# A change to a kernel

A Trainium2 kernel in raw Bass. Each change is traced through the code before it is run; then its result is given, and at the end why.

## The inputs

The reference program's inputs, by name, type and shape:

~~~text
x: float32 [64, 256, 512]
ctx_768: float32 [64, 256, 384]
L0_xattn_W_text: float32 [512, 512]
L0_xattn_b_text: float32 [512]
L0_xattn_W_audio: float32 [384, 512]
L0_xattn_b_audio: float32 [512]
L0_xattn_W_out: float32 [512, 512]
L0_xattn_b_out: float32 [512]
L0_xattn_g1: float32 [512]
L0_xattn_beta1: float32 [512]
L0_xattn_g2: float32 [512]
L0_xattn_beta2: float32 [512]
L0_xattn_g_out: float32 [512]
L0_xattn_beta_out: float32 [512]
~~~

## The kernel

This version passes the check below. Parts that the changes do not touch are left out, as marked.

~~~python
from contextlib import ExitStack
import numpy as np
import concourse.bass as bass
from concourse import mybir
F32 = mybir.dt.float32
F32R = mybir.dt.float32r
ALU = mybir.AluOpType
ACT = mybir.ActivationFunctionType
AX_X = mybir.AxisListType.X
P = 128
EPS = 1e-5
def cross_attention_kernel(nc, x_rows, xT, c_rows, cT, w_text, b_text, w_audio, b_audio, w_out, b_out,
                           g1, beta1, g2, beta2, g_out, beta_out, out):
    N, T, D = x_rows.shape[0], x_rows.shape[2], x_rows.shape[3]
    DC = c_rows.shape[3]
    H = w_text.shape[1]
    NB = 2
    LT = ST = T // NB
    L = S = LT * P
    DT, CT, HT = D // P, DC // P, H // P
    assert D == H == 4 * P and LT == ST == 2 and T == HT == DT and NB * L == 512 and N >= 6 and N % 2 == 0
    SCALE = float(1.0 / np.sqrt(np.float32(H)))
    with ExitStack() as stack:
        def sb(name, shape, dt=F32):
            return stack.enter_context(nc.sbuf_tensor(name, shape, dt))
        def bank(name):
            return stack.enter_context(nc.psum_tensor(name, [P, 512], F32))
        def sem(name):
            return stack.enter_context(nc.semaphore(name))
        ident = sb("ident", [P, P])
        neg_half, neg_one = sb("neg_half", [P, T]), sb("neg_one", [P, 1])
# ... lines 32 to 41 left out
        g1_col, beta1_col = sb("g1_col", [P, HT]), sb("beta1_col", [P, HT])
        g2_col, beta2_col = sb("g2_col", [P, HT]), sb("beta2_col", [P, HT])
        xT_in, cT_in = sb("xT_in", [P, DT, T * P]), sb("cT_in", [P, CT, T * P])
        c_kept = sb("c_kept", [P, T, DC])
        c_hi, c_lo = sb("c_hi", [P, T, DC], F32R), sb("c_lo", [P, T, DC], F32R)
        y_rows = [sb(f"y_rows{n}", [P, T, H]) for n in range(2)]
        xT_hi, xT_lo = sb("xT_hi", [P, DT, T * P], F32R), sb("xT_lo", [P, DT, T * P], F32R)
# ... lines 49 to 53 left out
        probs = sb("probs", [P, T, S])
        pT_hi, pT_lo = sb("pT_hi", [P, NB, ST * L], F32R), sb("pT_lo", [P, NB, ST * L], F32R)
        pcT_hi, pcT_lo = sb("pcT_hi", [P, CT, T * P], F32R), sb("pcT_lo", [P, CT, T * P], F32R)
        k_ssq, q_ssq = sb("k_ssq", [P, T]), sb("q_ssq", [P, T])
        k_ve, q_ve = sb("k_ve", [P, T]), sb("q_ve", [P, T])
        k_rs, q_rs = sb("k_rs", [P, T]), sb("q_rs", [P, T])
        y_bn, y_mv = sb("y_bn", [P, T, 6]), sb("y_mv", [P, T, 2])
        y_sc = sb("y_sc", [P, T, 3])
        row_max, neg_max = sb("row_max", [P, T]), sb("neg_max", [P, T])
        row_sum, row_inv = sb("row_sum", [P, T]), sb("row_inv", [P, T])
        wide = [bank(f"wide{t}") for t in range(T)]
        turn = [bank(f"turn{n}") for n in range(2)]
        score = [bank(f"score{b}") for b in range(NB)]
        wa_stage, wt_stage, wo_stage, waT_stage = k_cols, q_cols, y_rows[1], y_rows[0]
        wa_loaded, wo_loaded, wt_loaded = sem("wa_loaded"), sem("wo_loaded"), sem("wt_loaded")
        columns_loaded, rows_loaded = sem("columns_loaded"), sem("rows_loaded")
        x_loaded, c_loaded = sem("x_loaded"), sem("c_loaded")
        xT_loaded, cT_loaded = sem("xT_loaded"), sem("cT_loaded")
        stored = [sem(f"stored{t}") for t in range(T)]
        passed = sem("passed")
# ... lines 74 to 77 left out
        wt_hi_made, wt_split = sem("wt_hi_made"), sem("wt_split")
# ... lines 79 to 81 left out
        wao_done, wao_hi_made, wao_split = sem("wao_done"), sem("wao_hi_made"), sem("wao_split")
        bao_done, bao_made = sem("bao_done"), sem("bao_made")
        k_done, q_done, out_done = sem("k_done"), sem("q_done"), sem("out_done")
        k_sum_turned, q_sum_turned, pT_done = sem("k_sum_turned"), sem("q_sum_turned"), sem("pT_done")
        k_rs_spread, q_rs_spread = sem("k_rs_spread"), sem("q_rs_spread")
        score_done, pc_done = sem("score_done"), sem("pc_done")
        xT_hi_made, cT_hi_made = sem("xT_hi_made"), sem("cT_hi_made")
        k_centred, k_squared = sem("k_centred"), sem("k_squared")
        q_centred, q_squared, y_normed = sem("q_centred"), sem("q_squared"), sem("y_normed")
        kT_hi_made, qT_hi_made = sem("kT_hi_made"), sem("qT_hi_made")
        probs_made, pT_hi_made, pc_hi_made = sem("probs_made"), sem("pT_hi_made"), sem("pc_hi_made")
        xT_split, cT_split, pT_split, pc_split = sem("xT_split"), sem("cT_split"), sem("pT_split"), sem("pc_split")
        k_added, k_summed, k_ssq_made = sem("k_added"), sem("k_summed"), sem("k_ssq_made")
        q_added, q_summed, q_ssq_made = sem("q_added"), sem("q_summed"), sem("q_ssq_made")
        k_normed, q_normed = sem("k_normed"), sem("q_normed")
        kT_split, qT_split = sem("kT_split"), sem("qT_split")
        y_summed, y_stats, y_moments = sem("y_summed"), sem("y_stats"), sem("y_moments")
        max_made, neg_max_made, sums_inverted = sem("max_made"), sem("neg_max_made"), sem("sums_inverted")
        k_paired, q_paired = sem("k_paired"), sem("q_paired")
        k_var, q_var, y_var = sem("k_var"), sem("q_var"), sem("y_var")
        k_rstd, q_rstd, y_rstd = sem("k_rstd"), sem("q_rstd"), sem("y_rstd")
        y_scales = sem("y_scales")
        c_hi_made, c_split, x_biased = sem("c_hi_made"), sem("c_split"), sem("x_biased")
# ... lines 105 to 107 left out
        def wait(eng, semaphore, value):
            if not isinstance(value, int) or value > 0:
                eng.wait_ge(semaphore, value)
        def wait_apart(eng, semaphore, value):
            if not isinstance(value, int) or value > 0:
                eng.wait_ge(semaphore, value)
                eng.sem_inc(passed, 1)
# ... lines 115 to 124 left out
        def _(sp):
            def load_cT(i):
                sp.dma_start(cT_in[:], cT[i]).then_inc(cT_loaded, 16)
            def load_xT(i):
                sp.dma_start(xT_in[:], xT[i]).then_inc(xT_loaded, 16)
            def load_c(i):
                sp.dma_start(c_kept[:], c_rows[i]).then_inc(c_loaded, 16)
            def load_x(i, odd, t):
                sp.dma_start(y_rows[odd][:, t, :], x_rows[i, :, t, :]).then_inc(x_loaded, 16)
            sp.dma_start(wa_stage[:, 0:CT, :], w_audio.rearrange("(t p) h -> p t h", p=P)).then_inc(wa_loaded, 16)
            load_cT(0)
            columns = [(ba_col, b_audio), (bt_col, b_text), (g1_col, g1), (beta1_col, beta1),
# ... lines 137 to 146 left out
            def store_y(j, odd, t):
                wait_apart(sp, y_ready, T * j + t + 1)
                sp.dma_start(out[j, :, t, :], y_rows[odd][:, t, :]).then_inc(stored[t], 16)
            def step(i, odd, first=False, last=False):
                if not isinstance(i, int) or i >= 2:
                    store_y(i - 2, odd, 2)
                    store_y(i - 2, odd, 3)
                if not first:
                    wait_apart(sp, c_split, T * i)
                load_c(i)
                if not last:
                    wait_apart(sp, cT_split, CT * (i + 1))
                    load_cT(i + 1)
                if first:
                    wait_apart(sp, xT_split, DT)
                    load_xT(1)
                    sp.wait_ge(wao_done, CT)
                elif isinstance(i, int) and i == 1:
                    sp.wait_ge(bao_done, 1)
                for t in range(T):
                    if not isinstance(i, int) or i >= 2:
                        wait_apart(sp, stored[t], 16 * (i - 1))
                    load_x(i, odd, t)
                if not first and not last:
                    wait_apart(sp, xT_split, DT * (i + 1))
                    load_xT(i + 1)
                if not first:
                    store_y(i - 1, 1 - odd, 0)
                    store_y(i - 1, 1 - odd, 1)
            run_steps(sp, step)
            store_y(N - 2, 0, 2)
            store_y(N - 2, 0, 3)
            for t, by, count in ((0, 1, 1), (2, 1, 2), (1, 0, 1), (3, 1, 3)):
                sp.wait_ge(last_ready[by], count)
                sp.dma_start(out[N - 1, :, t, :], y_rows[1][:, t, :]).then_inc(stored[t], 16)
            for t in range(T):
                sp.wait_ge(stored[t], 16 * N)
        @block.tensor
        def _(pe):
# ... lines 186 to 194 left out
            def transposes(to, blocks):
                for m, b in enumerate(blocks):
                    done = nc.tensor.transpose(to[:, m * P:(m + 1) * P], b, ident[:])
                return done
# ... lines 199 to 205 left out
            def project_q(i, h):
                pe.wait_ge(k_centred, HT * i + h + 1)
                cols = slice(h * P, (h + 1) * P)
                terms = [(wt_hi[:, d, cols], wt_lo[:, d, cols], xT_hi[:, d, :], xT_lo[:, d, :]) for d in range(DT)]
                product(wide[h][:], terms, xT_split if h == 0 else None, DT * i).then_inc(q_done, 1)
            def turn_sum(i, to, summed, turned):
                pe.wait_ge(summed, i + 1)
                transposes(to, [square_sum[:, t * P:(t + 1) * P] for t in range(T)]).then_inc(turned, 1)
            def spread_rs(i, to, rs, rstd, spread):
                pe.wait_ge(rstd, i + 1)
                transposes(to, [rs[:, t:t + 1].broadcast_to([P, P]) for t in range(T)]).then_inc(spread, 1)
            def turn_p(j, b):
                pe.wait_ge(probs_made, T * j + LT * (b + 1))
                transposes(turn[b], [probs[:, LT * b + l, s * P:(s + 1) * P] for s in range(ST) for l in range(LT)]
                           ).then_inc(pT_done, 1)
            def scores(i, b, l):
                at = LT * b + l
# ... lines 223 to 250 left out
            def output(j, t):
                for d in range(CT):
                    output_part(j, t, d)
# ... lines 254 to 275 left out
            pe.wait_ge(wa_split, CT)
            def step(i, odd, first=False, last=False):
                j = i - 1
                project_k(i, 0)
                if not first:
                    turn_p(j, 0)
                project_k(i, 1)
                if not first:
                    turn_p(j, 1)
                project_k(i, 2)
                project_k(i, 3)
                if first:
                    pe.wait_ge(wt_split, DT)
                project_q(i, 0)
                if not first:
                    pe.wait_ge(pT_split, NB * j + 1)
                turn_sum(i, turn[0], k_summed, k_sum_turned)
                project_q(i, 1)
                spread_rs(i, turn[0], k_rs, k_rstd, k_rs_spread)
                project_q(i, 2)
                project_q(i, 3)
                if first:
                    fold_weights(0)
                else:
# ... lines 300 to 332 left out
            pe.wait_ge(q_centred, HT * N)
            output(N - 2, T - 1)
            turn_p(N - 1, 1)
            for b in range(NB):
                for d in range(CT):
                    if b == 0 and d == 2:
                        pe.wait_ge(pT_split, NB * (N - 1) + 1)
                    probs_context(N - 1, d, range(b, b + 1))
            for t in range(T):
                output(N - 1, t)
        @block.scalar
        def _(act):
            def xT_high(i, d):
                act.wait_ge(xT_loaded, 16 * (i + 1))
                wait(act, q_done, T * i)
                nc.scalar.copy(xT_hi[:, d, :], xT_in[:, d, :]).then_inc(xT_hi_made, 1)
            def cT_high(i, d):
                act.wait_ge(cT_loaded, 16 * (i + 1))
                wait(act, k_done, T * i)
                nc.scalar.copy(cT_hi[:, d, :], cT_in[:, d, :]).then_inc(cT_hi_made, 1)
            def pT_high(j, b):
                act.wait_ge(pT_done, NB * j + b + 1)
                wait(act, pc_done, CT * j)
                nc.scalar.copy(pT_hi[:, b, :], turn[b][:]).then_inc(pT_hi_made, 1)
            def pc_high(j, d):
                act.wait_ge(pc_done, CT * j + d + 1)
                wait(act, out_done, T * j)
                of = (score[0], score[1], turn[0])[d]
                nc.scalar.copy(pcT_hi[:, d, :], of[:]).then_inc(pc_hi_made, 1)
# ... lines 362 to 365 left out
            def k_centre(i, h):
                wait(act, kT_split, HT * (i - 1) + h + 1)
                wait(act, q_summed, i)
                centre(k_cols, h, bac_col, k_done, i, k_centred, k_squared)
            def q_centre(i, h):
                wait(act, qT_split, HT * (i - 1) + h + 1)
                act.wait_ge(k_summed, i + 1)
                centre(q_cols, h, btc_col, q_done, i, q_centred, q_squared)
            def k_high(i, h):
                act.wait_ge(k_normed, HT * i + h + 1)
                nc.scalar.activation(kT_hi[:, h, :], k_cols[:, h, :], ACT.Identity,
                                     bias=beta2_col[:, h:h + 1]).then_inc(kT_hi_made, 1)
            def q_high(i, h):
                act.wait_ge(q_normed, HT * i + h + 1)
                nc.scalar.activation(qT_hi[:, h, :], q_cols[:, h, :], ACT.Identity,
                                     bias=beta1_col[:, h:h + 1]).then_inc(qT_hi_made, 1)
            def y_norm(j, odd, t):
                act.wait_ge(y_scales, T * j + t + 1)
                nc.scalar.activation(y_rows[odd][:, t, :], y_rows[odd][:, t, :], ACT.Identity,
                                     scale=y_sc[:, t, 0:1], bias=y_sc[:, t, 1:2]).then_inc(y_normed, 1)
            def exponentials(i, b):
# ... lines 387 to 389 left out
                for l in range(LT):
                    at = LT * b + l
                    nc.scalar.activation(probs[:, at, :], score[b][:, l * S:(l + 1) * S], ACT.Exp,
                                         scale=SCALE, bias=neg_max[:, at:at + 1],
                                         accum_out=row_sum[:, at:at + 1]).then_inc(probs_made, 1)
            def wao_high(d):
                act.wait_ge(wao_done, d + 1)
                nc.scalar.copy(wao_hi[:, d, :], wide[d][:]).then_inc(wao_hi_made, 1)
# ... lines 398 to 411 left out
            waT_copy(3)
            act.wait_ge(wa_split, CT)
            act.wait_ge(b_centred, 2)
            def step(i, odd, first=False, last=False):
                j = i - 1
                if not first:
                    pT_high(j, 0)
                k_centre(i, 0)
                if not isinstance(i, int) or i >= 2:
                    y_norm(i - 2, odd, 2)
                if not first:
                    pT_high(j, 1)
                xT_high(i, 0)
                k_centre(i, 1)
                k_centre(i, 2)
                xT_high(i, 1)
                xT_high(i, 2)
                if not isinstance(i, int) or i >= 2:
                    y_norm(i - 2, odd, 3)
                xT_high(i, 3)
                k_centre(i, 3)
                if first:
                    act.wait_ge(wt_split, DT)
                q_centre(i, 0)
                q_centre(i, 1)
                k_high(i, 0)
                k_high(i, 1)
                q_centre(i, 2)
                k_high(i, 2)
                k_high(i, 3)
                q_centre(i, 3)
                if first:
                    wao_high(0)
                    wao_high(1)
                else:
                    for d in range(CT):
                        pc_high(j, d)
                for h in range(HT):
                    q_high(i, h)
                if first:
                    wao_high(2)
                if not last:
                    cT_high(i + 1, 0)
                    cT_high(i + 1, 1)
                    cT_high(i + 1, 2)
                if not first:
                    y_norm(j, 1 - odd, 0)
                exponentials(i, 0)
                if not first:
                    y_norm(j, 1 - odd, 1)
                exponentials(i, 1)
            run_steps(act, step)
            for b in range(NB):
                pT_high(N - 1, b)
            y_norm(N - 2, 0, 2)
            for d in range(CT):
                pc_high(N - 1, d)
            y_norm(N - 2, 0, 3)
# ... lines 470 to 472 left out
        def _(dve):
            def low(to, whole, hi):
                return nc.vector.tensor_tensor(to, whole, hi.bitcast(F32), ALU.subtract)
            def xT_low(i, d):
                dve.wait_ge(xT_hi_made, DT * i + d + 1)
                low(xT_lo[:, d, :], xT_in[:, d, :], xT_hi[:, d, :]).then_inc(xT_split, 1)
            def cT_low(i, d):
                dve.wait_ge(cT_hi_made, CT * i + d + 1)
                low(cT_lo[:, d, :], cT_in[:, d, :], cT_hi[:, d, :]).then_inc(cT_split, 1)
            def pT_low(j, b):
                dve.wait_ge(pT_hi_made, NB * j + b + 1)
                low(pT_lo[:, b, :], turn[b][:], pT_hi[:, b, :]).then_inc(pT_split, 1)
            def pc_low(j, d):
                dve.wait_ge(pc_hi_made, CT * j + d + 1)
                of = (score[0], score[1], turn[0])[d]
                low(pcT_lo[:, d, :], of[:], pcT_hi[:, d, :]).then_inc(pc_split, 1)
            def add_square(i, paired, squared, added):
                dve.wait_ge(paired, i + 1)
                dve.wait_ge(squared, HT * i + 3)
                nc.vector.tensor_tensor(squares[:, 2, :], squares[:, 0, :], squares[:, 2, :],
                                        ALU.add).then_inc(added, 1)
            def sum_squares(i, squared, added, summed, sum_turned, before):
                wait(dve, sum_turned, before)
                dve.wait_ge(added, i + 1)
                dve.wait_ge(squared, HT * (i + 1))
                nc.vector.tensor_tensor(square_sum[:], squares[:, 2, :], squares[:, 3, :],
                                        ALU.add).then_inc(summed, 1)
            def sum_rows(i, of, turned, ssq, made):
                dve.wait_ge(turned, i + 1)
                nc.vector.reduce_sum(ssq[:], of[:].rearrange("p (t f) -> p t f", t=T), AX_X).then_inc(made, 1)
# ... lines 503 to 513 left out
            def k_norm(i, h):
                norm(i, h, turn[0], k_cols, g2_col, k_centred, k_rs_spread, k_normed)
            def q_norm(i, h):
                norm(i, h, turn[1], q_cols, g1_col, q_centred, q_rs_spread, q_normed)
            def k_low(i, h):
                shifted_low(i, h, kT_lo, kT_hi, k_cols, beta2_col, kT_hi_made, kT_split)
# ... lines 520 to 528 left out
            def y_stat(j, odd, t):
                dve.wait_ge(y_summed, T * j + t + 1)
                nc.vector.bn_stats(y_bn[:, t, :], y_rows[odd][:, t, :]).then_inc(y_stats, 1)
            def y_moment(j, t):
                wait_apart(dve, y_stats, T * j + t + 1)
                nc.vector.bn_aggr(y_mv[:, t, :], y_bn[:, t, :]).then_inc(y_moments, 1)
            def maxima(i, b):
                tiles = slice(LT * b, LT * (b + 1))
                dve.wait_ge(score_done, NB * i + b + 1)
                nc.vector.reduce_max(row_max[:, tiles], score[b][:].rearrange("p (l s) -> p l s", l=LT),
                                     AX_X).then_inc(max_made, 1)
                dve.wait_ge(max_made, NB * i + b + 1)
                nc.vector.tensor_scalar(neg_max[:, tiles], row_max[:, tiles], -SCALE, None,
                                        ALU.mult).then_inc(neg_max_made, 1)
            def invert_sums(j):
                dve.wait_ge(probs_made, T * (j + 1))
                nc.vector.reciprocal(row_inv[:], row_sum[:]).then_inc(sums_inverted, 1)
            def finish_last(t):
                rows = y_rows[1][:, t, :]
                dve.wait_ge(y_normed, T * (N - 1) + t + 1)
                nc.vector.tensor_tensor(rows, rows, go_row[:], ALU.mult).then_inc(last_scaled[1], 1)
                dve.wait_ge(last_scaled[1], max(t, 1))
                nc.vector.tensor_tensor(rows, rows, betao_row[:], ALU.add).then_inc(last_ready[1], 1)
# ... lines 552 to 578 left out
            dve.wait_ge(b_mean_made, 1)
            for n, (to, of) in enumerate(((bac_col, ba_col), (btc_col, bt_col))):
                nc.vector.tensor_scalar(to[:], of[:], b_mean[:, n:n + 1], None, ALU.add).then_inc(b_centred, 1)
            dve.wait_ge(wt_loaded, 16)
            weights_means(wt_stage, DT, wt_mean, wt_summed, wt_mean_made)
            def step(i, odd, first=False, last=False):
                j = i - 1
                if not first:
                    invert_sums(j)
                    pT_low(j, 0)
                    pT_low(j, 1)
                xT_low(i, 0)
                if first:
                    for d in range(DT):
                        weights_low(wt_lo, wt_hi, wt_stage, d, wt_mean, wt_hi_made, wt_split)
                xT_low(i, 1)
                xT_low(i, 2)
                add_square(i, k_paired, k_squared, k_added)
                xT_low(i, 3)
                sum_squares(i, k_squared, k_added, k_summed, q_sum_turned, i)
                sum_rows(i, turn[0], k_sum_turned, k_ssq, k_ssq_made)
                k_norm(i, 0)
                k_norm(i, 1)
                k_low(i, 0)
                k_norm(i, 2)
                k_norm(i, 3)
                k_low(i, 1)
                add_square(i, q_paired, q_squared, q_added)
                k_low(i, 2)
                sum_squares(i, q_squared, q_added, q_summed, k_sum_turned, i + 1)
                k_low(i, 3)
                if not first:
                    pc_low(j, 0)
                sum_rows(i, turn[1], q_sum_turned, q_ssq, q_ssq_made)
                if not first:
                    pc_low(j, 1)
                    pc_low(j, 2)
# ... lines 616 to 631 left out
                    y_sum(j, 1 - odd, 1)
                if not last:
                    cT_low(i + 1, 0)
                if not first:
                    y_stat(j, 1 - odd, 0)
                    y_stat(j, 1 - odd, 1)
                    y_moment(j, 0)
                if not last:
                    cT_low(i + 1, 1)
                if not first:
                    y_moment(j, 1)
                    y_sum(j, 1 - odd, 2)
                    if not last:
                        y_sum(j, 1 - odd, 3)
                if not last:
                    cT_low(i + 1, 2)
                maxima(i, 0)
                maxima(i, 1)
                if not first:
                    y_stat(j, 1 - odd, 2)
                    if not last:
                        y_stat(j, 1 - odd, 3)
                    y_moment(j, 2)
                    if not last:
                        y_moment(j, 3)
            run_steps(dve, step)
# ... lines 658 to 673 left out
                finish_last(t)
        @block.gpsimd
        def _(pool):
            def scales(i, t, moments, mv, sc, var, rstd, made):
                at = T * i + t + 1
                wait_apart(pool, moments, at)
                nc.gpsimd.tensor_scalar(sc[:, t, 2:3], mv[:, t, 1:2], EPS, 1.0, ALU.add, ALU.mult).then_inc(var, 1)
                pool.wait_ge(var, at)
                nc.gpsimd.tensor_tensor(sc[:, t, 0:1], sc[:, t, 2:3], neg_half[:, 0:1], ALU.pow).then_inc(rstd, 1)
                wait_apart(pool, rstd, at)
                nc.gpsimd.tensor_scalar(sc[:, t, 1:2], mv[:, t, 0:1], sc[:, t, 0:1], neg_one[:, 0:1],
                                        ALU.mult, ALU.mult).then_inc(made, 1)
            def pair_squares(i, squared, paired):
                pool.wait_ge(squared, HT * i + 2)
                nc.gpsimd.tensor_tensor(squares[:, 0, :], squares[:, 0, :], squares[:, 1, :],
                                        ALU.add).then_inc(paired, 1)
            def row_rstd(i, ssq_made, ssq, ve, rs, var, rstd):
                wait_apart(pool, ssq_made, i + 1)
                nc.gpsimd.tensor_scalar(ve[:], ssq[:], 1.0 / H, EPS, ALU.mult, ALU.add).then_inc(var, 1)
                pool.wait_ge(var, i + 1)
                nc.gpsimd.tensor_tensor(rs[:], ve[:], neg_half[:], ALU.pow).then_inc(rstd, 1)
            def y_scale(j, t):
                scales(j, t, y_moments, y_mv, y_sc, y_var, y_rstd, y_scales)
            def split_c(i, t):
                if t == 0:
                    wait_apart(pool, c_loaded, 16 * (i + 1))
                    wait_apart(pool, pc_done, CT * i)
                nc.gpsimd.tensor_scalar(c_hi[:, t, :], c_kept[:, t, :], 1.0, 1.0, ALU.mult,
                                        ALU.mult).then_inc(c_hi_made, 1)
                pool.wait_ge(c_hi_made, T * i + t + 1)
                nc.gpsimd.tensor_tensor(c_lo[:, t, :], c_kept[:, t, :], c_hi[:, t, :].bitcast(F32),
                                        ALU.subtract).then_inc(c_split, 1)
            def bias_x(i, odd):
                wait_apart(pool, x_loaded, 16 * T * (i + 1))
                wait_apart(pool, x_biased, 16 * i)
                nc.gpsimd.dma_start(y_rows[odd][:], bao_row[:].rearrange("p (o h) -> p o h", o=1).broadcast_to([P, T, H]),
                                    accum_op=ALU.add).then_inc(x_biased, 16)
# ... lines 711 to 726 left out
            nc.gpsimd.affine_select(out=ident[:], in_=ident[:], compare_op=ALU.not_equal, fill=1.0, base=0,
                                    pattern=[[-1, P]], channel_multiplier=1).then_inc(ident_made, 1)
            nc.gpsimd.memset(ones[:], 1.0).then_inc(ident_made, 1)
            pool.wait_ge(wt_mean_made, 1)
            for d in range(DT):
                nc.gpsimd.tensor_scalar(wt_hi[:, d, :], wt_stage[:, d, :], wt_mean[:, d:d + 1], 1.0, ALU.add,
                                        ALU.mult).then_inc(wt_hi_made, 1)
            def step(i, odd, first=False, last=False):
                j = i - 1
                pair_squares(i, k_squared, k_paired)
                if not isinstance(i, int) or i >= 2:
                    finish_y(i - 2, odd, 2)
                    finish_y(i - 2, odd, 3)
                row_rstd(i, k_ssq_made, k_ssq, k_ve, k_rs, k_var, k_rstd)
                if not first:
                    bias_x(i, odd)
                pair_squares(i, q_squared, q_paired)
                row_rstd(i, q_ssq_made, q_ssq, q_ve, q_rs, q_var, q_rstd)
                if first:
                    pool.wait_ge(bao_made, 1)
                    pool.wait_ge(wao_done, CT)
                    bias_x(i, odd)
                for t in range(T):
                    split_c(i, t)
                if not first:
                    y_scale(j, 0)
                    y_scale(j, 1)
                    finish_y(j, 1 - odd, 0)
                    y_scale(j, 2)
                    y_scale(j, 3)
                    finish_y(j, 1 - odd, 1)
            run_steps(pool, step)
            for t in (2, 3):
                finish_y(N - 2, 0, t)
            for t in range(T):
                y_scale(N - 1, t)
            finish_last(1)
_INS = ["L0_xattn_W_text", "L0_xattn_b_text", "L0_xattn_W_audio", "L0_xattn_b_audio",
        "L0_xattn_W_out", "L0_xattn_b_out", "L0_xattn_g1", "L0_xattn_beta1", "L0_xattn_g2", "L0_xattn_beta2",
        "L0_xattn_g_out", "L0_xattn_beta_out"]
def kernel(**inputs):
# ... lines 768 to 773 left out
    B, L, D = x.shape
    DC = ctx.shape[2]
    N, TOK = B // 2, 2 * L
    T = TOK // P
# ... lines 778 to 784 left out
    for name, of in laid_out + [(name, inputs[name]) for name in _INS]:
        a = _np.ascontiguousarray(of)
        arrays[f"in_{name}"] = a
        args.append(nc.dram_tensor(f"in_{name}", a.shape, _mybir.dt.from_np(a.dtype), kind="ExternalInput").ap())
    out = nc.dram_tensor("out", arrays["in_x_rows"].shape, _mybir.dt.float32, kind="ExternalOutput").ap()
# ... lines 790 to 794 left out
~~~

## The check

Each version is built for the chip and then run in the instruction-level simulator with its race detector on. The run must end, and the outputs must be finite and agree with the reference within bounds. A version can fail by a data race, a semaphore race, a deadlock, NaN or inf, wrong values, a read of memory that it has not written, or a refusal by the build. The simulator fills memory that was never written with NaN and refuses most reads of bytes that still belong to an earlier tile.

## Change 1, to the kernel above

~~~diff
--- before.py
+++ after.py
@@ -59,7 +59,7 @@
         k_rs, q_rs = sb("k_rs", [P, T]), sb("q_rs", [P, T])
         y_bn, y_mv = sb("y_bn", [P, T, 6]), sb("y_mv", [P, T, 2])
         y_sc = sb("y_sc", [P, T, 3])
-        row_max, neg_max = sb("row_max", [P, T]), sb("neg_max", [P, T])
+        neg_max = sb("neg_max", [P, T])
         row_sum, row_inv = sb("row_sum", [P, T]), sb("row_inv", [P, T])
         wide = [bank(f"wide{t}") for t in range(T)]
         turn = [bank(f"turn{n}") for n in range(2)]
@@ -67,7 +67,8 @@
         wa_stage, wt_stage, wo_stage, waT_stage = k_cols, q_cols, y_rows[1], y_rows[0]
         wa_loaded, wo_loaded, wt_loaded = sem("wa_loaded"), sem("wo_loaded"), sem("wt_loaded")
         columns_loaded, rows_loaded = sem("columns_loaded"), sem("rows_loaded")
-        x_loaded, c_loaded = sem("x_loaded"), sem("c_loaded")
+        x_loaded = [sem(f"x_loaded{n}") for n in range(2)]
+        c_loaded = sem("c_loaded")
         xT_loaded, cT_loaded = sem("xT_loaded"), sem("cT_loaded")
         stored = [sem(f"stored{t}") for t in range(T)]
         passed = sem("passed")
@@ -86,6 +87,7 @@
         k_rs_spread, q_rs_spread = sem("k_rs_spread"), sem("q_rs_spread")
         score_done, pc_done = sem("score_done"), sem("pc_done")
         xT_hi_made, cT_hi_made = sem("xT_hi_made"), sem("cT_hi_made")
+        xT_negated = sem("xT_negated")
         k_centred, k_squared = sem("k_centred"), sem("k_squared")
         q_centred, q_squared, y_normed = sem("q_centred"), sem("q_squared"), sem("y_normed")
         kT_hi_made, qT_hi_made = sem("kT_hi_made"), sem("qT_hi_made")
@@ -96,7 +98,7 @@
         k_normed, q_normed = sem("k_normed"), sem("q_normed")
         kT_split, qT_split = sem("kT_split"), sem("qT_split")
         y_summed, y_stats, y_moments = sem("y_summed"), sem("y_stats"), sem("y_moments")
-        max_made, neg_max_made, sums_inverted = sem("max_made"), sem("neg_max_made"), sem("sums_inverted")
+        q_scaled, neg_max_made, sums_inverted = sem("q_scaled"), sem("neg_max_made"), sem("sums_inverted")
         k_paired, q_paired = sem("k_paired"), sem("q_paired")
         k_var, q_var, y_var = sem("k_var"), sem("q_var"), sem("y_var")
         k_rstd, q_rstd, y_rstd = sem("k_rstd"), sem("q_rstd"), sem("y_rstd")
@@ -130,7 +132,7 @@
             def load_c(i):
                 sp.dma_start(c_kept[:], c_rows[i]).then_inc(c_loaded, 16)
             def load_x(i, odd, t):
-                sp.dma_start(y_rows[odd][:, t, :], x_rows[i, :, t, :]).then_inc(x_loaded, 16)
+                sp.dma_start(y_rows[odd][:, t, :], x_rows[i, :, t, :]).then_inc(x_loaded[odd], 16)
             sp.dma_start(wa_stage[:, 0:CT, :], w_audio.rearrange("(t p) h -> p t h", p=P)).then_inc(wa_loaded, 16)
             load_cT(0)
             columns = [(ba_col, b_audio), (bt_col, b_text), (g1_col, g1), (beta1_col, beta1),
@@ -147,35 +149,30 @@
             def store_y(j, odd, t):
                 wait_apart(sp, y_ready, T * j + t + 1)
                 sp.dma_start(out[j, :, t, :], y_rows[odd][:, t, :]).then_inc(stored[t], 16)
+            load_c(0)
             def step(i, odd, first=False, last=False):
-                if not isinstance(i, int) or i >= 2:
-                    store_y(i - 2, odd, 2)
-                    store_y(i - 2, odd, 3)
-                if not first:
-                    wait_apart(sp, c_split, T * i)
-                load_c(i)
                 if not last:
                     wait_apart(sp, cT_split, CT * (i + 1))
                     load_cT(i + 1)
-                if first:
-                    wait_apart(sp, xT_split, DT)
-                    load_xT(1)
+                    wait_apart(sp, xT_split, 16 * (i + 1))
+                    load_xT(i + 1)
+                if first:
                     sp.wait_ge(wao_done, CT)
                 elif isinstance(i, int) and i == 1:
                     sp.wait_ge(bao_done, 1)
+                else:
+                    for t in range(T):
+                        store_y(i - 2, odd, t)
                 for t in range(T):
                     if not isinstance(i, int) or i >= 2:
                         wait_apart(sp, stored[t], 16 * (i - 1))
                     load_x(i, odd, t)
-                if not first and not last:
-                    wait_apart(sp, xT_split, DT * (i + 1))
-                    load_xT(i + 1)
-                if not first:
-                    store_y(i - 1, 1 - odd, 0)
-                    store_y(i - 1, 1 - odd, 1)
+                if not last:
+                    wait_apart(sp, c_split, T * (i + 1))
+                    load_c(i + 1)
             run_steps(sp, step)
-            store_y(N - 2, 0, 2)
-            store_y(N - 2, 0, 3)
+            for t in range(T):
+                store_y(N - 2, 0, t)
             for t, by, count in ((0, 1, 1), (2, 1, 2), (1, 0, 1), (3, 1, 3)):
                 sp.wait_ge(last_ready[by], count)
                 sp.dma_start(out[N - 1, :, t, :], y_rows[1][:, t, :]).then_inc(stored[t], 16)
@@ -207,7 +204,9 @@
                 pe.wait_ge(k_centred, HT * i + h + 1)
                 cols = slice(h * P, (h + 1) * P)
                 terms = [(wt_hi[:, d, cols], wt_lo[:, d, cols], xT_hi[:, d, :], xT_lo[:, d, :]) for d in range(DT)]
-                product(wide[h][:], terms, xT_split if h == 0 else None, DT * i).then_inc(q_done, 1)
+                if h == 0:
+                    pe.wait_ge(xT_split, 16 * (i + 1))
+                product(wide[h][:], terms).then_inc(q_done, 1)
             def turn_sum(i, to, summed, turned):
                 pe.wait_ge(summed, i + 1)
                 transposes(to, [square_sum[:, t * P:(t + 1) * P] for t in range(T)]).then_inc(turned, 1)
@@ -216,7 +215,7 @@
                 transposes(to, [rs[:, t:t + 1].broadcast_to([P, P]) for t in range(T)]).then_inc(spread, 1)
             def turn_p(j, b):
                 pe.wait_ge(probs_made, T * j + LT * (b + 1))
-                transposes(turn[b], [probs[:, LT * b + l, s * P:(s + 1) * P] for s in range(ST) for l in range(LT)]
+                transposes(score[b], [probs[:, LT * b + l, s * P:(s + 1) * P] for s in range(ST) for l in range(LT)]
                            ).then_inc(pT_done, 1)
             def scores(i, b, l):
                 at = LT * b + l
@@ -276,23 +275,19 @@
             pe.wait_ge(wa_split, CT)
             def step(i, odd, first=False, last=False):
                 j = i - 1
-                project_k(i, 0)
-                if not first:
-                    turn_p(j, 0)
-                project_k(i, 1)
-                if not first:
-                    turn_p(j, 1)
-                project_k(i, 2)
-                project_k(i, 3)
+                for h in range(HT):
+                    project_k(i, h)
                 if first:
                     pe.wait_ge(wt_split, DT)
                 project_q(i, 0)
-                if not first:
-                    pe.wait_ge(pT_split, NB * j + 1)
                 turn_sum(i, turn[0], k_summed, k_sum_turned)
                 project_q(i, 1)
                 spread_rs(i, turn[0], k_rs, k_rstd, k_rs_spread)
+                if not first:
+                    turn_p(j, 0)
                 project_q(i, 2)
+                if not first:
+                    turn_p(j, 1)
                 project_q(i, 3)
                 if first:
                     fold_weights(0)
@@ -342,10 +337,17 @@
                 output(N - 1, t)
         @block.scalar
         def _(act):
-            def xT_high(i, d):
+            def xT_high(i):
                 act.wait_ge(xT_loaded, 16 * (i + 1))
                 wait(act, q_done, T * i)
-                nc.scalar.copy(xT_hi[:, d, :], xT_in[:, d, :]).then_inc(xT_hi_made, 1)
+                nc.scalar.copy(xT_hi[:], xT_in[:]).then_inc(xT_hi_made, 1)
+            def xT_minus(i):
+                act.wait_ge(xT_hi_made, i + 1)
+                nc.scalar.mul(xT_lo[:], xT_hi[:].bitcast(F32), -1.0).then_inc(xT_negated, 1)
+            def c_high(i):
+                act.wait_ge(c_loaded, 16 * (i + 1))
+                wait(act, pc_done, CT * i)
+                nc.scalar.copy(c_hi[:], c_kept[:]).then_inc(c_hi_made, 1)
             def cT_high(i, d):
                 act.wait_ge(cT_loaded, 16 * (i + 1))
                 wait(act, k_done, T * i)
@@ -353,7 +355,7 @@
             def pT_high(j, b):
                 act.wait_ge(pT_done, NB * j + b + 1)
                 wait(act, pc_done, CT * j)
-                nc.scalar.copy(pT_hi[:, b, :], turn[b][:]).then_inc(pT_hi_made, 1)
+                nc.scalar.copy(pT_hi[:, b, :], score[b][:]).then_inc(pT_hi_made, 1)
             def pc_high(j, d):
                 act.wait_ge(pc_done, CT * j + d + 1)
                 wait(act, out_done, T * j)
@@ -390,7 +392,7 @@
                 for l in range(LT):
                     at = LT * b + l
                     nc.scalar.activation(probs[:, at, :], score[b][:, l * S:(l + 1) * S], ACT.Exp,
-                                         scale=SCALE, bias=neg_max[:, at:at + 1],
+                                         bias=neg_max[:, at:at + 1],
                                          accum_out=row_sum[:, at:at + 1]).then_inc(probs_made, 1)
             def wao_high(d):
                 act.wait_ge(wao_done, d + 1)
@@ -412,32 +414,31 @@
             waT_copy(3)
             act.wait_ge(wa_split, CT)
             act.wait_ge(b_centred, 2)
+            act.wait_ge(q_scaled, 2)
             def step(i, odd, first=False, last=False):
                 j = i - 1
-                if not first:
-                    pT_high(j, 0)
+                late = not isinstance(i, int) or i >= 2
+                if first:
+                    xT_high(0)
+                    xT_minus(0)
                 k_centre(i, 0)
-                if not isinstance(i, int) or i >= 2:
-                    y_norm(i - 2, odd, 2)
-                if not first:
-                    pT_high(j, 1)
-                xT_high(i, 0)
+                if not first:
+                    exponentials(j, 1)
                 k_centre(i, 1)
                 k_centre(i, 2)
-                xT_high(i, 1)
-                xT_high(i, 2)
-                if not isinstance(i, int) or i >= 2:
-                    y_norm(i - 2, odd, 3)
-                xT_high(i, 3)
                 k_centre(i, 3)
-                if first:
-                    act.wait_ge(wt_split, DT)
                 q_centre(i, 0)
+                if late:
+                    y_norm(i - 2, odd, 0)
                 q_centre(i, 1)
+                if not first:
+                    pT_high(j, 0)
                 k_high(i, 0)
                 k_high(i, 1)
+                k_high(i, 2)
+                if not first:
+                    pT_high(j, 1)
                 q_centre(i, 2)
-                k_high(i, 2)
                 k_high(i, 3)
                 q_centre(i, 3)
                 if first:
@@ -446,23 +447,34 @@
                 else:
                     for d in range(CT):
                         pc_high(j, d)
-                for h in range(HT):
-                    q_high(i, h)
+                if late:
+                    y_norm(i - 2, odd, 1)
+                if not last:
+                    xT_high(i + 1)
+                q_high(i, 0)
+                q_high(i, 1)
+                if not last:
+                    xT_minus(i + 1)
+                q_high(i, 2)
+                q_high(i, 3)
                 if first:
                     wao_high(2)
+                c_high(i)
+                if late:
+                    y_norm(i - 2, odd, 2)
                 if not last:
                     cT_high(i + 1, 0)
                     cT_high(i + 1, 1)
                     cT_high(i + 1, 2)
-                if not first:
-                    y_norm(j, 1 - odd, 0)
+                if late:
+                    y_norm(i - 2, odd, 3)
                 exponentials(i, 0)
-                if not first:
-                    y_norm(j, 1 - odd, 1)
-                exponentials(i, 1)
             run_steps(act, step)
+            exponentials(N - 1, 1)
             for b in range(NB):
                 pT_high(N - 1, b)
+            y_norm(N - 2, 0, 0)
+            y_norm(N - 2, 0, 1)
             y_norm(N - 2, 0, 2)
             for d in range(CT):
                 pc_high(N - 1, d)
@@ -473,15 +485,12 @@
         def _(dve):
             def low(to, whole, hi):
                 return nc.vector.tensor_tensor(to, whole, hi.bitcast(F32), ALU.subtract)
-            def xT_low(i, d):
-                dve.wait_ge(xT_hi_made, DT * i + d + 1)
-                low(xT_lo[:, d, :], xT_in[:, d, :], xT_hi[:, d, :]).then_inc(xT_split, 1)
             def cT_low(i, d):
                 dve.wait_ge(cT_hi_made, CT * i + d + 1)
                 low(cT_lo[:, d, :], cT_in[:, d, :], cT_hi[:, d, :]).then_inc(cT_split, 1)
             def pT_low(j, b):
                 dve.wait_ge(pT_hi_made, NB * j + b + 1)
-                low(pT_lo[:, b, :], turn[b][:], pT_hi[:, b, :]).then_inc(pT_split, 1)
+                low(pT_lo[:, b, :], score[b][:], pT_hi[:, b, :]).then_inc(pT_split, 1)
             def pc_low(j, d):
                 dve.wait_ge(pc_hi_made, CT * j + d + 1)
                 of = (score[0], score[1], turn[0])[d]
@@ -535,11 +544,8 @@
             def maxima(i, b):
                 tiles = slice(LT * b, LT * (b + 1))
                 dve.wait_ge(score_done, NB * i + b + 1)
-                nc.vector.reduce_max(row_max[:, tiles], score[b][:].rearrange("p (l s) -> p l s", l=LT),
-                                     AX_X).then_inc(max_made, 1)
-                dve.wait_ge(max_made, NB * i + b + 1)
-                nc.vector.tensor_scalar(neg_max[:, tiles], row_max[:, tiles], -SCALE, None,
-                                        ALU.mult).then_inc(neg_max_made, 1)
+                nc.vector.reduce_max(neg_max[:, tiles], score[b][:].rearrange("p (l s) -> p l s", l=LT),
+                                     AX_X, negate=True).then_inc(neg_max_made, 1)
             def invert_sums(j):
                 dve.wait_ge(probs_made, T * (j + 1))
                 nc.vector.reciprocal(row_inv[:], row_sum[:]).then_inc(sums_inverted, 1)
@@ -579,36 +585,36 @@
             dve.wait_ge(b_mean_made, 1)
             for n, (to, of) in enumerate(((bac_col, ba_col), (btc_col, bt_col))):
                 nc.vector.tensor_scalar(to[:], of[:], b_mean[:, n:n + 1], None, ALU.add).then_inc(b_centred, 1)
+            for of in (g1_col, beta1_col):
+                nc.vector.tensor_scalar(of[:], of[:], SCALE, None, ALU.mult).then_inc(q_scaled, 1)
             dve.wait_ge(wt_loaded, 16)
             weights_means(wt_stage, DT, wt_mean, wt_summed, wt_mean_made)
             def step(i, odd, first=False, last=False):
                 j = i - 1
-                if not first:
-                    invert_sums(j)
-                    pT_low(j, 0)
-                    pT_low(j, 1)
-                xT_low(i, 0)
                 if first:
                     for d in range(DT):
                         weights_low(wt_lo, wt_hi, wt_stage, d, wt_mean, wt_hi_made, wt_split)
-                xT_low(i, 1)
-                xT_low(i, 2)
+                if not first:
+                    invert_sums(j)
                 add_square(i, k_paired, k_squared, k_added)
-                xT_low(i, 3)
                 sum_squares(i, k_squared, k_added, k_summed, q_sum_turned, i)
                 sum_rows(i, turn[0], k_sum_turned, k_ssq, k_ssq_made)
                 k_norm(i, 0)
                 k_norm(i, 1)
+                if not first:
+                    pT_low(j, 0)
+                k_norm(i, 2)
                 k_low(i, 0)
-                k_norm(i, 2)
                 k_norm(i, 3)
+                if not first:
+                    pT_low(j, 1)
                 k_low(i, 1)
+                k_low(i, 2)
                 add_square(i, q_paired, q_squared, q_added)
-                k_low(i, 2)
                 sum_squares(i, q_squared, q_added, q_summed, k_sum_turned, i + 1)
+                if not first:
+                    pc_low(j, 0)
                 k_low(i, 3)
-                if not first:
-                    pc_low(j, 0)
                 sum_rows(i, turn[1], q_sum_turned, q_ssq, q_ssq_made)
                 if not first:
                     pc_low(j, 1)
@@ -632,25 +638,23 @@
                     y_sum(j, 1 - odd, 1)
                 if not last:
                     cT_low(i + 1, 0)
+                    cT_low(i + 1, 1)
+                maxima(i, 0)
+                if not last:
+                    cT_low(i + 1, 2)
+                if not first:
+                    y_sum(j, 1 - odd, 2)
+                maxima(i, 1)
+                if not first and not last:
+                    y_sum(j, 1 - odd, 3)
                 if not first:
                     y_stat(j, 1 - odd, 0)
                     y_stat(j, 1 - odd, 1)
-                    y_moment(j, 0)
-                if not last:
-                    cT_low(i + 1, 1)
-                if not first:
-                    y_moment(j, 1)
-                    y_sum(j, 1 - odd, 2)
-                    if not last:
-                        y_sum(j, 1 - odd, 3)
-                if not last:
-                    cT_low(i + 1, 2)
-                maxima(i, 0)
-                maxima(i, 1)
-                if not first:
                     y_stat(j, 1 - odd, 2)
                     if not last:
                         y_stat(j, 1 - odd, 3)
+                    y_moment(j, 0)
+                    y_moment(j, 1)
                     y_moment(j, 2)
                     if not last:
                         y_moment(j, 3)
@@ -674,15 +678,19 @@
                 finish_last(t)
         @block.gpsimd
         def _(pool):
-            def scales(i, t, moments, mv, sc, var, rstd, made):
-                at = T * i + t + 1
-                wait_apart(pool, moments, at)
-                nc.gpsimd.tensor_scalar(sc[:, t, 2:3], mv[:, t, 1:2], EPS, 1.0, ALU.add, ALU.mult).then_inc(var, 1)
-                pool.wait_ge(var, at)
-                nc.gpsimd.tensor_tensor(sc[:, t, 0:1], sc[:, t, 2:3], neg_half[:, 0:1], ALU.pow).then_inc(rstd, 1)
-                wait_apart(pool, rstd, at)
-                nc.gpsimd.tensor_scalar(sc[:, t, 1:2], mv[:, t, 0:1], sc[:, t, 0:1], neg_one[:, 0:1],
-                                        ALU.mult, ALU.mult).then_inc(made, 1)
+            def scales(j, t):
+                at = T * j + t + 2
+                both = slice(t, t + 2)
+                wait_apart(pool, y_moments, at)
+                nc.gpsimd.tensor_scalar(y_sc[:, both, 2:3], y_mv[:, both, 1:2], EPS, 1.0, ALU.add,
+                                        ALU.mult).then_inc(y_var, 2)
+                pool.wait_ge(y_var, at)
+                nc.gpsimd.tensor_tensor(y_sc[:, both, 0:1], y_sc[:, both, 2:3], neg_half[:, 0:2].rearrange("p (t o) -> p t o", o=1),
+                                        ALU.pow).then_inc(y_rstd, 2)
+                wait_apart(pool, y_rstd, at)
+                for n in (t, t + 1):
+                    nc.gpsimd.tensor_scalar(y_sc[:, n, 1:2], y_mv[:, n, 0:1], y_sc[:, n, 0:1], neg_one[:, 0:1],
+                                            ALU.mult, ALU.mult).then_inc(y_scales, 1)
             def pair_squares(i, squared, paired):
                 pool.wait_ge(squared, HT * i + 2)
                 nc.gpsimd.tensor_tensor(squares[:, 0, :], squares[:, 0, :], squares[:, 1, :],
@@ -692,19 +700,16 @@
                 nc.gpsimd.tensor_scalar(ve[:], ssq[:], 1.0 / H, EPS, ALU.mult, ALU.add).then_inc(var, 1)
                 pool.wait_ge(var, i + 1)
                 nc.gpsimd.tensor_tensor(rs[:], ve[:], neg_half[:], ALU.pow).then_inc(rstd, 1)
-            def y_scale(j, t):
-                scales(j, t, y_moments, y_mv, y_sc, y_var, y_rstd, y_scales)
+            def add_xT(i):
+                wait_apart(pool, xT_negated, i + 1)
+                nc.gpsimd.dma_start(xT_lo[:], xT_in[:], accum_op=ALU.add).then_inc(xT_split, 16)
             def split_c(i, t):
                 if t == 0:
-                    wait_apart(pool, c_loaded, 16 * (i + 1))
-                    wait_apart(pool, pc_done, CT * i)
-                nc.gpsimd.tensor_scalar(c_hi[:, t, :], c_kept[:, t, :], 1.0, 1.0, ALU.mult,
-                                        ALU.mult).then_inc(c_hi_made, 1)
-                pool.wait_ge(c_hi_made, T * i + t + 1)
+                    pool.wait_ge(c_hi_made, i + 1)
                 nc.gpsimd.tensor_tensor(c_lo[:, t, :], c_kept[:, t, :], c_hi[:, t, :].bitcast(F32),
                                         ALU.subtract).then_inc(c_split, 1)
             def bias_x(i, odd):
-                wait_apart(pool, x_loaded, 16 * T * (i + 1))
+                wait_apart(pool, x_loaded[odd], 8 * T * (i - odd) + 16 * T)
                 wait_apart(pool, x_biased, 16 * i)
                 nc.gpsimd.dma_start(y_rows[odd][:], bao_row[:].rearrange("p (o h) -> p o h", o=1).broadcast_to([P, T, H]),
                                     accum_op=ALU.add).then_inc(x_biased, 16)
@@ -727,39 +732,45 @@
             nc.gpsimd.affine_select(out=ident[:], in_=ident[:], compare_op=ALU.not_equal, fill=1.0, base=0,
                                     pattern=[[-1, P]], channel_multiplier=1).then_inc(ident_made, 1)
             nc.gpsimd.memset(ones[:], 1.0).then_inc(ident_made, 1)
+            add_xT(0)
             pool.wait_ge(wt_mean_made, 1)
             for d in range(DT):
                 nc.gpsimd.tensor_scalar(wt_hi[:, d, :], wt_stage[:, d, :], wt_mean[:, d:d + 1], 1.0, ALU.add,
                                         ALU.mult).then_inc(wt_hi_made, 1)
             def step(i, odd, first=False, last=False):
                 j = i - 1
+                late = not isinstance(i, int) or i >= 2
                 pair_squares(i, k_squared, k_paired)
-                if not isinstance(i, int) or i >= 2:
+                if late:
+                    scales(i - 2, 0)
+                row_rstd(i, k_ssq_made, k_ssq, k_ve, k_rs, k_var, k_rstd)
+                if late:
+                    scales(i - 2, 2)
+                pair_squares(i, q_squared, q_paired)
+                if not first:
+                    bias_x(j, 1 - odd)
+                if late:
+                    finish_y(i - 2, odd, 0)
+                row_rstd(i, q_ssq_made, q_ssq, q_ve, q_rs, q_var, q_rstd)
+                if late:
+                    finish_y(i - 2, odd, 1)
+                if not last:
+                    add_xT(i + 1)
+                for t in range(T):
+                    split_c(i, t)
+                if late:
                     finish_y(i - 2, odd, 2)
                     finish_y(i - 2, odd, 3)
-                row_rstd(i, k_ssq_made, k_ssq, k_ve, k_rs, k_var, k_rstd)
-                if not first:
-                    bias_x(i, odd)
-                pair_squares(i, q_squared, q_paired)
-                row_rstd(i, q_ssq_made, q_ssq, q_ve, q_rs, q_var, q_rstd)
                 if first:
                     pool.wait_ge(bao_made, 1)
-                    pool.wait_ge(wao_done, CT)
-                    bias_x(i, odd)
-                for t in range(T):
-                    split_c(i, t)
-                if not first:
-                    y_scale(j, 0)
-                    y_scale(j, 1)
-                    finish_y(j, 1 - odd, 0)
-                    y_scale(j, 2)
-                    y_scale(j, 3)
-                    finish_y(j, 1 - odd, 1)
             run_steps(pool, step)
-            for t in (2, 3):
+            scales(N - 2, 0)
+            scales(N - 2, 2)
+            for t in range(T):
                 finish_y(N - 2, 0, t)
-            for t in range(T):
-                y_scale(N - 1, t)
+            bias_x(N - 1, 1)
+            scales(N - 1, 0)
+            scales(N - 1, 2)
             finish_last(1)
 _INS = ["L0_xattn_W_text", "L0_xattn_b_text", "L0_xattn_W_audio", "L0_xattn_b_audio",
         "L0_xattn_W_out", "L0_xattn_b_out", "L0_xattn_g1", "L0_xattn_beta1", "L0_xattn_g2", "L0_xattn_beta2",
~~~

### Trace

1. Hunks in order.
- `row_max` is dropped. `x_loaded` becomes two semaphores; `xT_negated` and `q_scaled` are added; `max_made` goes.
- SP: `load_c` moves one step ahead, `xT_split` is counted in 16s, and all four stores of item i-2 sit in step i.
- PE: `project_q` waits 16*(i+1); `turn_p` writes `score[b]` instead of `turn[b]` and moves after `spread_rs`; the `pT_split` wait before `turn_sum` goes.
- ACT: whole-buffer `xT_high`, new `xT_minus` and `c_high`; `pT_high` reads `score[b]`; Exp loses `scale`; `exponentials(j, 1)` slides into the next step; the `wt_split` wait goes.
- DVE: `xT_low` goes; `pT_low` reads `score[b]`; `reduce_max` negates into `neg_max`; g1 and beta1 are scaled; the order changes.
- Pool: paired `scales`, an accumulating DMA `add_xT`, `split_c` makes only the low part, and `bias_x` is one step late.

2. Scaling. `g1_col` and `beta1_col` are multiplied by SCALE before ACT passes `act.wait_ge(q_scaled, 2)`. The query is `q*g1+beta1`, so scores arrive scaled, and `-max` is the right bias for an unscaled Exp. `neg_max` has its writer, `maxima`.

3. Counts. `x_loaded[odd]`: i=0 gives 64, i=1 gives 64, i=2 and i=3 give 128. Each parity receives 64 per item, and the next item of that parity is loaded only after the stores, so each wait asks for the full total. `stored[t]` at i=2 waits 16, which is the store of item 0; at i=N-1 it waits 16*(N-2), which is item N-3. These agree.

4. `xT_lo`. Could `xT_minus(i + 1)` overwrite operands still read by `project_q(i)`? `xT_high(i + 1)` first waits `q_done` at T*(i+1), and `xT_minus` follows its `xT_hi_made`. `add_xT` waits `xT_negated`. Then `load_xT(i + 1)` waits `xT_split` at 16*(i+1), which covers both the copy and the DMA reading `xT_in`. The order holds.

5. Is the accumulating DMA legal into F32R? The Trainium skill's DMA page assigns both accumulation and casts, including any cast to float32r, to GpSimd, which issues this one. It does not state whether both may go together, so a small doubt stays.

6. The removed `wt_split` wait on ACT: `wt_stage` is `q_cols`, and `q_centre(0, 0)` writes it. Its input is `wide[0]` from `project_q(0, 0)`, with `q_done` passed to `centre`. PE still executes `pe.wait_ge(wt_split, DT)` before that product. Within `centre` the wait is left out, but `q_centre` also waits `k_summed`, which DVE increments after `weights_low` in its queue.

7. `c_hi` and `c_lo`. `c_high(i)` waits `c_loaded` and `pc_done` at CT*i; Pool waits `c_hi_made` at i+1, inheriting both. `load_c(i + 1)` waits `c_split` at T*(i+1), after the last Pool read, and each Pool tile's read of `c_hi` follows the ACT copy. Closed.

8. Middle-trip deadlock, i=2. ACT: `exponentials(1, 1)` frees `invert_sums(1)`. PE: `turn_p(1, 0)` follows `spread_rs`; ACT reaches `pT_high(1, 0)` after `q_centre(2, 1)`, whose product precedes that turn. DVE has `k_norm` 0 and 1 before `pT_low(1, 0)`. ACT then needs `k_norm` 2 for `k_high(2, 2)`, which DVE issues right after `pT_low(1, 0)`. `pT_high(1, 1)` needs the turn after `project_q(2, 2)`, already possible. No cycle appears in the printed part.

9. Pool, middle trip. `scales(i - 2, 0)` waits `y_moments` at T*(i-2)+2, produced in the previous DVE step. `finish_y(i - 2, odd, 0)` precedes the query `row_rstd`, and its `y_norm` follows only `q_centre(i, 0)`. `bias_x(j, 1 - odd)` needs rows that SP loaded after the prior item's stores. No cycle.

10. `score[b]` inside a step. `turn_p(j, b)` waits `probs_made` at T*j+LT*(b+1), so both Exp reads of that bank are complete. The later pc product overwrites `score[0]` and `score[1]`; the step's own calls are left out, so their waits cannot be quoted.

11. Last trip on PE. The tail is printed and unchanged:
`turn_p(N - 1, 1)`, then `for b in range(NB): for d in range(CT):` with `if b == 0 and d == 2: pe.wait_ge(pT_split, NB * (N - 1) + 1)`.
The targets follow from `pc_high`: d=0 is `score[0]`, d=1 is `score[1]`, d=2 is `turn[0]`. With the old buffers only d=2 hit a bank holding transposed probabilities, `turn[0]`, and the wait of 2N-1 protected it. `score[1]` then held only scores already consumed.

12. Now `turn_p(N - 1, 1)` puts transposed probabilities in `score[1]`. Two readers follow: `nc.scalar.copy(pT_hi[:, 1, :], score[1][:])` and `low(pT_lo[:, 1, :], score[1][:], ...)`. The second reader's completion is `pT_split` = 2N. Pass b=0, d=1 writes `score[1]`, and it uses only half b=0, whose data are ready at `pT_split` = 2N-1. Does a printed line hold d=1 back until 2N? The only printed wait sits at d=2 and asks 2N-1. `pT_low(N - 1, 0)` precedes `pT_low(N - 1, 1)`, so 2N-1 says nothing about the second read.

13. Could `probs_context` wait for 2N itself? Its body is left out. The b-outer loop is built to start b=0 before half 1 is ready, so its natural need is 2N-1. Queue order on PE puts d=1 after the transposes, which is precisely the overwrite. The writes can meet the ACT and DVE reads of the same bank, and the Trainium skill's PSUM page makes a TensorE write meeting another engine's read in one bank and quadrant an error, with wrong data.

14. Tail of ACT: `y_norm(N - 2, 0, 2)` now needs `y_moments` for tile 3 because scales are paired. The DVE tail that makes that moment is partly left out, so a deadlock there can be neither shown nor excluded.

15. Weighing. The tail overwrite of `score[1]` by the b=0, d=1 product, unordered with `pT_high(N - 1, 1)` and `pT_low(N - 1, 1)`, is the finding that printed lines support. The F32R accumulating DMA and the hidden DVE tail are lesser doubts. The forecast is a data race on the PSUM bank `score[1]`, with the reservation that `probs_context` is unseen.

Verdict before the run: it fails with a data race (chance of passing: 17 in 100).

### Result

The version failed with a data race.

~~~text
PsumBankConflict: PSUM bank conflict (core 0): PE WRITE(score1) and the earlier Activation READ(score1) both use PSUM bank 7, partitions 0-31, and nothing orders them: the earlier instruction is Activation instruction #1375 and engine PE is only synchronized with Activation instructions through #1374.
Prior Instruction I-2826 : ACT TensorCopy wait:S[pc_done]>=93 out=[dt.float32r@pT_hi_set+512:[[1024, 128], [1, 512]]] in=[dt.float32@score1_set:[[512, 128], [1, 512]]]  update:S[pT_hi_made]++1
Current Instruction I-2035 :  PE Matmult out=[dt.float32@score1_set:[[512, 128], [1, 256]]] in=[dt.float32r@pT_hi_set:[[1024, 128], [1, 256]], dt.float32r@c_hi_set+128:[[1536, 128], [1, 128]]] start_tensor_calc=True stop_tensor_calc=False tile_size=(128, 128) tile_position=(0, 0) 
~~~

## Trying a fix

Steps 11 to 13 found this. Matmult I-2035 is the tail's b=0, d=1 product into `score1`, bank 7; TensorCopy I-2826, #1375, is `pT_high(N - 1, 1)`, while PE has followed Activation only through #1374. A repair must hold d=1 until `pT_split` reaches 2N, which also covers the DVE read.

~~~diff
--- before.py
+++ after.py
@@ -331,6 +331,6 @@
             for b in range(NB):
                 for d in range(CT):
-                    if b == 0 and d == 2:
-                        pe.wait_ge(pT_split, NB * (N - 1) + 1)
+                    if b == 0 and d < 2:
+                        pe.wait_ge(pT_split, NB * (N - 1) + d + 1)
                     probs_context(N - 1, d, range(b, b + 1))
             for t in range(T):
~~~

Before d=0 the wait asks 2N-1, before d=1 it asks 2N, so each score bank is overwritten only after its ACT copy and DVE subtraction. `turn_p(N - 1, 1)` and both `pT_high` calls precede any need for the new products, so no cycle shows. The d=2 product inherits 2N. The left-out DVE tail remains the risk: the paired `scales(N - 2, 2)` may wait there for a moment made too late. Chance of passing: 80 in 100.

The patched version passed the check.

The run confirms that the two waits order the tail's products after the readers of the score banks, and shows no deadlock; the patched version was not run on a chip. It cures the fault. It gives up an overlap: d=2 of half 0 writes `turn[0]`, yet now also follows `pT_low(N - 1, 1)`. Calling d=2 before d=1 in half 0 alone, with 2N asked only at d=1, might keep it; that order rests on the left-out body of `probs_context`. The wait at d=0 was not tested alone.

## Why change 1 failed

The deciding rule is on the Trainium skill's PSUM page: a TensorE write and another engine's access of one bank and quadrant must be ordered. Before the change half 1 lay in `turn[1]`, which none of these products writes, and the wait for 2N-1 (63, since the 93 of the message is 3*(N-1) and so N is 32) protected half 0 in `turn[0]`. On a chip (not run) an overlap raises `PSUM_COLLISION` and gives wrong reads; an earlier write loses probabilities.

The trace in hindsight. The forecast was right, and steps 11 and 12 decided it; both hold. Step 13 partly guessed at the unseen `probs_context`; the message confirms that nothing in it waits for the second copy before the b=0, d=1 write. The doubts of steps 5 and 14, the accumulating DMA into F32R and a deadlock in the tail, are settled for the build and the simulator by the patched version, which keeps those lines. Steps 6, 10 and 14 touched left-out lines and said so.

To carry over. When data moves to another PSUM bank, recheck every later writer of that bank in the epilogue as well as in the loop, and count whether its wait covers the last reader there or only an earlier half.
